# A change to a kernel

A Trainium2 kernel in raw Bass. Each change is traced through the code before it is run; then its result is given, and at the end why.

## The inputs

From the reference program:

~~~python
kernel_name = 'mk_macaron_d1_jaxref_r8_57dfd8'
~~~

The reference program's inputs, by name, type and shape:

~~~text
L0_attn_hidden_states: float32 [4, 1024, 128]
L0_attn_Wq: float32 [128, 128]
L0_attn_bq: float32 [128]
L0_attn_Wk: float32 [128, 128]
L0_attn_bk: float32 [128]
L0_attn_Wv: float32 [128, 128]
L0_attn_bv: float32 [128]
L0_attn_Wo: float32 [128, 128]
L0_attn_bo: float32 [128]
L0_ffn_gate_w: float32 [8, 128]
L0_ffn_w_gate: float32 [8, 512, 128]
L0_ffn_w_up: float32 [8, 512, 128]
L0_ffn_w_down: float32 [8, 128, 512]
~~~

## The kernel

This version passes the check below. Parts that the changes do not touch are left out, as marked.

~~~python
import numpy as np
import concourse.bass as bass
from concourse import mybir
from concourse.alu_op_type import AluOpType as ALU
from contextlib import ExitStack
F32 = mybir.dt.float32
BF16 = mybir.dt.bfloat16
I32 = mybir.dt.int32
ACT = mybir.ActivationFunctionType
AX = mybir.AxisListType
B, N, D = 4, 1024, 128
E, I = 8, 512
CAP = N // E * 2
H, HD = 16, 8
P = 128
CH = N // P
T = B * CH
IC = I // P
SH = CAP // P
HB = 2
# ... lines 21 to 29 left out
RUN = 2 * E
# ... lines 31 to 34 left out
def tables():
# ... lines 36 to 48 left out
    for i, key in enumerate([("p", 2, 0), ("p", 2, 1)] + [("f", 2, n) for n in range(5, NF)]):
        late[32 * (NQ - 2) + 20 + 2 * i] = key
    order = [("f", 0, n) for n in range(NF)]
    order += [place[at] for at in sorted(place) if at[0] < RUN]
    order += [late[at] for at in sorted(late)]
    order += [place[at] for at in sorted(place) if at[0] >= RUN]
    side = {key: i for i, key in enumerate(order)}
    behind = {(8, 20): ("p", 0, 0), (8, 23): ("p", 0, 1), (12, 20): ("p", 1, 0), (12, 23): ("p", 1, 1),
              (14, 16): ("f", 2, 0), (14, 19): ("f", 2, 1), (14, 22): ("f", 2, 2), (14, 25): ("f", 2, 3),
              (14, 29): ("f", 2, 4)}
    ring, m = {}, 0
    for q in range(NQ):
        for a in range(32):
            ring[q, a] = m
            m += 1
# ... lines 64 to 71 stand in the diff
    return place, late, side, behind, ring, m, window, win
def program(nc, t, x1, out, zd, qk, vp, md, ud, dd, rd):
    ctx = ExitStack()
    with ctx:
        def sb(name, shape, dt):
            return ctx.enter_context(nc.sbuf_tensor(name, shape, dt))
        def pb(name, shape, dt=F32):
            return ctx.enter_context(nc.psum_tensor(name, shape, dt))
        def sem(name):
            return ctx.enter_context(nc.semaphore(name))
        place, late, side, behind, ring, RINGS, window, win = tables()
        X = sb("X", [P, T, D], F32)
        mv = sb("mv", [P, T, 2], F32)
        ident = sb("ident", [P, P], F32)
        identb = sb("identb", [P, P], BF16)
# ... lines 87 to 89 left out
        veps = sb("veps", [P, T], F32)
        sd = sb("sd", [P, T], F32)
        rstd = sb("rstd", [P, T], F32)
        shift = sb("shift", [P, T], F32)
# ... lines 94 to 137 left out
        onehot = sb("onehot", [P, HB, CH, CAP], BF16)
# ... lines 139 to 148 left out
        cos = sb("cos", [P, N], F32)
        sin = sb("sin", [P, N], F32)
# ... lines 151 to 160 left out
        parts = sb("parts", [P, 2, 3, N], BF16)
        pair = sb("pair", [P, CH, 256], F32)
        Kst = [sb(f"Kst{i}", [P, 2, N], BF16) for i in range(2)]
        Qst = [sb(f"Qst{i}", [P, 2, N], BF16) for i in range(2)]
        vst = pair[:, :, :].rearrange("p x y -> p (x y)").rearrange("p (g c h k) -> p g c h k", g=4, c=CH, h=4)
        Kst.append(pair[:, 0:4, :].rearrange("p x y -> p (x y)").bitcast(BF16).rearrange("p (j n) -> p j n", j=2))
        Qst.append(pair[:, 4:8, :].rearrange("p x y -> p (x y)").bitcast(BF16).rearrange("p (j n) -> p j n", j=2))
        Vst = [sb(f"Vst{i}", [P, CH, 4, 16], F32) for i in range(3)]
        Pt = sb("Pt", [P, 4, 2, 1024], F32)
        U = [sb(f"U{i}", [P, N], F32) for i in range(3)]
        mx2 = sb("mx2", [P, 3, 4, CH, 2], F32)
        mx = sb("mx", [P, 4, CH], F32)
        onesm = sb("onesm", [P, 4, CH], F32)
        mres = sb("mres", [P, 4, CH], F32)
        mparts = sb("mparts", [P, 4, 3, CH], BF16)
# ... lines 176 to 181 stand in the diff
        ye = [ye[:, 0:4, :], ye[:, 4:8, :]]
        sg = Pt[:, 1, 0, :].rearrange("p (i n) -> p i n", i=2)
        hid = [Pt[:, 2 + i, :, :].rearrange("p a (b n) -> p (a b) n", b=2) for i in range(2)]
        pS = pb("pS", [P, 3, 512])
        pA = [pb(f"pA{i}", [P, 2, 512]) for i in range(2)]
        pO = pb("pO", [P, 512])
        pG = [pS[:, 0, :], pS[:, 1, :]]
        pU = [pS[:, 2, :], pO[:, :]]
        pI, pT = pA[0][:, 0, :], pA[0][:, 1, :]
        sidebank, pY = pA[1][:, 0, :], pA[1][:, 1, :]
        s_early = sem("early")
        s_const = sem("const")
        s_aconst = sem("aconst")
        s_x = [sem(f"x{b}") for b in range(B)]
        s_copy = sem("copy")
# ... lines 197 to 204 left out
        s_room = sem("room")
# ... lines 206 to 212 left out
        s_onehot = sem("onehot")
        s_comp = sem("comp")
# ... lines 215 to 224 left out
        s_held = sem("held")
        s_ye = sem("ye")
        s_scat = [sem(f"scat{b}") for b in range(B)]
        s_bvb = sem("bvb")
        s_wr = sem("wr")
        s_win = sem("win")
        s_winr = sem("winr")
        s_v = sem("v")
        s_vs = sem("vs")
        s_vst = sem("vst")
        s_mul = sem("mul")
        s_roped = sem("roped")
        s_hi = sem("hi")
        s_rest = sem("rest")
        s_mid = sem("mid")
# ... lines 240 to 246 stand in the diff
        s_mp = sem("mp")
        s_mx = sem("mx")
        s_rows = sem("rows")
        s_mt = sem("mt")
        s_mT = sem("mT")
        s_md = sem("md")
        s_mrow = [sem(f"mrow{i}") for i in range(3)]
        s_S = sem("S")
        s_exp = sem("exp")
        s_pv = sem("pv")
        s_U = sem("U")
        s_ust = [sem(f"ust{i}") for i in range(3)]
        s_nd = [sem(f"nd{i}") for i in range(2)]
        s_inv = sem("inv")
        s_rd = sem("rd")
# ... lines 262 to 277 left out
        def turned(i):
            b, g = i % B, 2 * (i % 2) + 1
            if i // B == 1:
                return (s_side, side["s", 1 + g] + 1) if b < 2 else (s_win, win["T", g] + 1)
# ... lines 282 to 285 left out
        def adds_before(j):
            return 256 * (j // RUN) + 32 * (j % E)
# ... lines 288 to 291 left out
        def _(sp):
# ... lines 293 to 324 left out
            for a, b in ((turn[:, :], t["turn"]), (wqT[:, :, :], t["wqkT"]), (wq[:, :, :], t["wqk"]), (bq[:, :], t["bqk"]),
                         (wv[:, :], t["wv"]), (wo[:, :], t["wo"]), (bvc[:, :], t["bv"]),
                         (bo[:, :], t["bo"].partition_broadcast(P)), (cos[:, :], t["cos"]), (sin[:, :], t["sin"])):
# ... lines 328 to 330 left out
            def store_parts(u):
                b, op = u // 2, u % 2
                sp.wait_ge(s_parts, u + 1)
                for g in range(G):
                    for r in range(2):
                        sp.dma_start(qk[op, b * G + g, r].rearrange("k p n -> p k n"),
                                     parts[32 * g + 16 * r:32 * g + 16 * r + 16, u % 2, :, :]).then_inc(s_partst[u % 2], 16)
            def store_values(b):
                if b < 2:
                    sp.wait_ge(*was_read(("s", 10 * b + 14)))
                else:
                    sp.wait_ge(s_vs, 2 * b - 2)
                sp.dma_start(vp[b * G:(b + 1) * G].rearrange("g p f -> p g f"),
                             vst.rearrange("p g c h k -> p g (c h k)")).then_inc(s_vst, 16)
            def load(q):
                k = q % 3
                if q == 0:
                    sp.wait_ge(s_partst[0], 128)
                    sp.wait_ge(s_partst[1], 128)
                    sp.wait_ge(s_vst, 16)
                    sp.wait_ge(s_rows, 6)
                if q == 2:
                    sp.wait_ge(s_vst, 16 * B)
                    sp.wait_ge(s_rows, 8)
                if q == G:
                    for i in range(2):
                        sp.wait_ge(s_partst[i], 128 * B)
                for op, dst, blocks in ((0, Qst[k], ((0, 0, 3), (3, 0, 2), (5, 0, 1))),
                                        (1, Kst[k], ((0, 0, 1), (1, 0, 1), (2, 0, 1), (3, 1, 1), (4, 1, 1), (5, 2, 1)))):
                    for r in range(2):
                        rows = qk[op][:, r].rearrange("q k (d j) n -> q (k d) (j n)", j=2)[q]
                        for block, part, n in blocks:
                            sp.dma_start(dst[64 * r + 8 * block:64 * r + 8 * (block + n), :, :].rearrange("p j n -> p (j n)"),
                                         rows[8 * part:8 * (part + n), :]).then_inc(s_ld[k], 16)
                sp.dma_start(Vst[k][:, :, :, :].rearrange("p c h k -> p (c h k)"), vp[q]).then_inc(s_ld[k], 16)
            def maxima(q):
                k = q % 3
                sp.wait_ge(s_mT, q + 1)
                sp.dma_start(md, mT[:, :]).then_inc(s_md, 16)
                sp.wait_ge(s_md, 16 * q + 16)
                for r in range(2):
                    sp.dma_start(Qst[k][64 * r + 48:64 * r + ROWS, :, :],
                                 md.rearrange("(j r t c) n -> r t j (c n)", j=2, r=2, t=3)[r]).then_inc(s_mrow[k], 16)
            def store(q):
                k = q % 3
                sp.wait_ge(s_U, 2 * q + 3)
                for h in range(4):
                    sp.dma_start(ud[q, h], U[k][32 * h:32 * h + 8, :]).then_inc(s_ust[k], 16)
                    sp.dma_start(dd[q, h:h + 1], U[k][32 * h + 8:32 * h + 9, :]).then_inc(s_ust[k], 16)
# ... lines 380 to 400 left out
            def last_group(half):
                cols = slice(half * 512, (half + 1) * 512)
                sp.wait_ge(s_U, 2 * NQ + half)
                for a, kind in ((num, 0), (den, 1)):
                    for h in range(4):
                        sp.dma_start(a[96 + 8 * h:104 + 8 * h, 1, cols],
                                     U[(NQ - 1) % 3][32 * h + 8 * kind:32 * h + 8 * kind + 8, cols]).then_inc(s_nd[1 - half], 16)
# ... lines 408 to 416 left out
                load_weights(j)
            store_values(0)
            store_parts(0)
            load_weights(15)
            store_parts(1)
            load_weights(16)
            load(0)
            load_weights(17)
            store_parts(2)
            store_values(1)
            for b in range(2, B):
                sp.wait_ge(s_scat[b], 256)
                load_x(b, x1_in)
            store_parts(3)
# ... lines 431 to 443 stand in the diff
                    load_inverse(q // 4 - 1)
                if q + 2 < NQ:
                    load(q + 2)
                if q == 13:
                    store_z(8)
                    store_z(9)
                if q + 1 < NQ:
                    maxima(q + 1)
                if q in (4, 8, 12):
                    load_results(q // 4 - 1)
                if q in (5, 9, 13):
                    store_inverse(q // 4 - 1)
                if q == 9:
                    write_out(0)
# ... lines 458 to 470 left out
        def _(pool):
            GP = nc.gpsimd
            GP.memset(ones[:, :], 1.0).then_inc(s_fill, 1)
            GP.memset(halves[:, :, :], 0.5).then_inc(s_fill, 1)
# ... lines 475 to 477 left out
            for n, (a, value) in enumerate(rows):
                GP.memset(a, value).then_inc(s_rows, 1)
# ... lines 480 to 492 left out
            def scatter(j):
                acc = x1[j // E] if j < RUN else out
# ... lines 495 to 498 left out
                for b in batches(j):
                    if j >= RUN and j % E == 0:
# ... lines 501 to 504 left out
                for k in range(HB * SH):
                    pool.indirect_dma_start(
                        acc, bass.IndirectOffsetOnAxis(rows[j % 4][:, k:k + 1], 0),
                        ye[j % 2][:, k, :], None, compute_op=ALU.add
                    ).then_inc(s_scat[batches(j)[k // SH]], 16)
            def gains(hh):
                v = vals[hh % 2][:, :, :, :].rearrange("p t e k -> p (t e) k")
                flat = lambda a: a[:, :, :].rearrange("p c r -> p (c r)")
                pool.wait_ge(s_const, 16 * 8)
                pool.wait_ge(s_affc, hh + 1)
                if hh >= 2:
                    pool.wait_ge(s_comp, E * (hh - 1))
                n = 6 * hh
                GP.tensor_tensor(half[:, :, :], affc[:, :, :], halves[:, :, :], ALU.mult).then_inc(s_vals, 1)
                pool.wait_ge(s_vals, n + 1)
                GP.tensor_copy(v[:, :, 2], flat(half)).then_inc(s_vals, 1)
                pool.wait_ge(s_vals, n + 2)
                GP.tensor_tensor(flat(res[0]), flat(half), v[:, :, 2], ALU.subtract).then_inc(s_vals, 1)
                pool.wait_ge(s_vals, n + 3)
                GP.tensor_copy(v[:, :, 3], flat(res[0])).then_inc(s_vals, 1)
                pool.wait_ge(s_vals, n + 4)
                GP.tensor_tensor(flat(res[1]), flat(res[0]), v[:, :, 3], ALU.subtract).then_inc(s_vals, 1)
# ... lines 527 to 542 stand in the diff
                GP.tensor_tensor(mparts[:, :, 0, :], mx[:, :, :], onesm[:, :, :], ALU.mult).then_inc(s_pool, 1)
                pool.wait_ge(s_pool, 3 * q + 1)
                GP.tensor_tensor(mres[:, :, :], mx[:, :, :], mparts[:, :, 0, :], ALU.subtract).then_inc(s_pool, 1)
                pool.wait_ge(s_pool, 3 * q + 2)
                GP.tensor_tensor(mparts[:, :, 1, :], mres[:, :, :], onesm[:, :, :], ALU.mult).then_inc(s_pool, 1)
                pool.wait_ge(s_pool, 3 * q + 3)
                GP.tensor_tensor(mparts[:, :, 2, :], mres[:, :, :], mparts[:, :, 1, :], ALU.subtract).then_inc(s_mp, 1)
            def add_bias(b):
                pool.wait_ge(s_zhi, B + b + 1)
                for n in range(b * CH, (b + 1) * CH):
                    last = GP.tensor_tensor(X[:, n, :], X[:, n, :], bo[:, :], ALU.add)
                last.then_inc(s_xb, 1)
            def normalise(i):
                pool.wait_ge(s_shift, i + 1)
                pool.wait_ge(*turned(i - 2))
                pool.wait_ge(s_zst, 64)
                for n in range(CH):
                    r = i % B * CH + n
                    last = GP.tensor_scalar(Z[:, i % 2 * CH + n, :], X[:, r, :], mv[:, r, 0:1], rstd[:, r:r + 1],
                                            ALU.subtract, ALU.mult)
# ... lines 563 to 568 left out
            gather(1)
            pool.wait_ge(s_aconst, 16 * 10)
            GP.tensor_tensor(bvb[:, :], ones[:, :], bvc[:, 0:1].to_broadcast([P, D]), ALU.mult).then_inc(s_bvb, 1)
            for it in range(RUN):
                if 13 <= it:
                    lowest(it - 13)
                if it in (12, 13):
                    rest(it - 12)
                if it:
                    scatter(it - 1)
                if it + 2 < RUN:
                    gather(it + 2)
                if it == 2:
                    gains(1)
                if it in (14, 15):
# ... lines 584 to 607 stand in the diff
                pool.wait_ge(s_den[b % 2], 256 * (b // 2 + 1))
                GP.tensor_tensor(num[:, b % 2, :], num[:, b % 2, :], den[:, b % 2, :], ALU.mult).then_inc(s_ctx, 1)
            for q in range(1, NQ):
# ... lines 611 to 616 stand in the diff
                    add_bias(q - 1)
                if q == 13:
                    normalise(8)
                    normalise(9)
                if q == 14:
                    gains(2)
            gather(RUN)
            gather(RUN + 1)
            for it in range(RUN, NIT):
                if it > RUN:
                    scatter(it - 1)
                if it + 2 < NIT:
                    gather(it + 2)
                if it == 19:
                    gains(3)
# ... lines 632 to 635 left out
        def _(act):
            S = nc.scalar
            def deviation(i):
                act.wait_ge(s_ve, i + 1)
                S.activation(sd[:, tiles(i)], veps[:, tiles(i)], ACT.Sqrt).then_inc(s_sd, 1)
            def normalise(i, first=0):
# ... lines 642 to 646 left out
                for n in range(first, CH):
                    r = i % B * CH + n
                    last = S.activation(Z[:, i % 2 * CH + n, :], X[:, r, :], ACT.Identity, bias=shift[:, r:r + 1], scale=rstd[:, r:r + 1])
# ... lines 650 to 652 left out
            def front(hh, n):
                key = ("f", hh, n)
                if n < 4:
                    act.wait_ge(*written(key))
                    S.activation(ZT[:, n * 512:(n + 1) * 512], sidebank, ACT.Copy).then_inc(s_room, 1)
                elif n == 4:
                    act.wait_ge(*was_read(key))
                    S.activation(lexp[:, :, :], lsub[:, :, :], ACT.Exp).then_inc(s_lexp, 1)
                elif n < 7:
                    act.wait_ge(*written(key))
                    S.activation(affT[:, (n - 5) * 512:(n - 4) * 512], sidebank, ACT.Copy).then_inc(s_room, 1)
            def values_out(u, bank):
                if u % 2 == 0 and u >= 2:
                    act.wait_ge(s_vst, 16 * (u // 2))
                if u == 0:
                    act.wait_ge(s_rows, 1)
                for g in range(G):
                    last = S.activation(vst[:, g, 4 * (u % 2):4 * (u % 2) + 4, :, 0:8],
                                        bank.rearrange("p (k g h d) -> p g k h d", k=4, g=4, h=4)[:, g], ACT.Copy)
                return last
            def high(u):
# ... lines 674 to 683 stand in the diff
                    act.wait_ge(*written(key))
                    S.activation(ZT[:, (m - 1) * 512:m * 512], sidebank, ACT.Copy).then_inc(s_room, 1)
                elif m >= 5 and (m - 5) % 5 == 4:
                    u = (m - 5) // 5
                    act.wait_ge(*written(key))
                    values_out(u, sidebank).then_inc(s_room, 1)
                    high(u)
            def between(it, k):
                key = place.get((it, k))
                if key and key[0] == "f":
                    front(key[1], key[2])
                if key and key[0] == "s":
                    setup(key[1])
                if (it, k) == (0, 0):
                    deviation(2)
# ... lines 699 to 710 left out
                if (it, k) == (12, 2):
                    middle(0)
                if (it, k) == (13, 3):
                    middle(1)
                if (it, k) == (15, 0):
                    middle(2)
# ... lines 717 to 722 left out
            def turn_tokens(j):
# ... lines 724 to 726 left out
                S.activation(xt[:, j % 2, :], pT, ACT.Copy).then_inc(s_xt, 1)
            def expert(it):
                last = it + 1 in (RUN, NIT)
                for u in range(IC):
# ... lines 731 to 734 left out
                    S.activation(sg[:, u % 2, :], pG[u % 2], ACT.Silu).then_inc(s_silu, 1)
# ... lines 736 to 746 left out
            normalise(0, 4)
            deviation(1)
            normalise(1, 4)
            for n in range(8):
                front(0, n)
            act.wait_ge(s_lexp, 1)
            S.activation(warm[:, :], sd[:, 0:8], ACT.Silu)
            turn_tokens(0)
            for it in range(RUN):
                expert(it)
            middle(3)
            def window_use(key):
                act.wait_ge(s_win, win[key] + 1)
                return pS[:, win[key] % 3, :]
# ... lines 761 to 772 stand in the diff
                values_out(u, pO[:, :]).then_inc(s_vs, 1)
            deviation(6)
            deviation(7)
            act.wait_ge(s_sd, 8)
            S.activation(warm[:, :], sd[:, 0:8], ACT.Exp)
            normalise(6)
            turned_half(0)
            turned_half(1)
            normalise(7)
            for i in range(4):
                projected(4, i)
            value_rows(4)
            turned_half(2)
            turned_half(3)
# ... lines 787 to 810 stand in the diff
            act.nop().then_inc(s_U, 1)
            def result(q, half):
                k = q % 3
                act.wait_ge(s_pv, 16 * q + 8 * half + 12)
                act.wait_ge(s_ust[k], 128 * (q // 3) + 16)
                S.activation(U[k][:, half * 512:(half + 1) * 512], pO[:, :], ACT.Copy).then_inc(s_U, 1)
            def group(q):
                k = q % 3
                for s in range(16):
                    for j in range(2):
                        act.wait_ge(s_S, 32 * q + 2 * s + j + 1)
                        act.wait_ge(s_pv, 16 * q + s + 1)
                        for r in range(2):
                            S.activation(Pt[:, s % 4, j, r * 512:(r + 1) * 512], pS[:, bank_of(k, 4 * s + 2 * j + r), :], ACT.Exp,
                                         scale=SCALE).then_inc(s_exp, 1)
                        if j and s == 1 and q:
                            result(q - 1, 1)
                        if j and s == 9:
                            result(q, 0)
                        if 4 * s + 2 * j + 2 == TURN and q + 1 < NQ:
# ... lines 831 to 843 stand in the diff
                        deviation(9)
                        act.wait_ge(s_sd, 10)
                        S.activation(warm[:, :], sd[:, 0:8], ACT.Exp)
                    if q == 13 and s == 11:
                        front(2, 4)
            for q in range(NQ):
                group(q)
            result(NQ - 1, 1)
            deviation(10)
            act.wait_ge(s_sd, 11)
            S.activation(warm[:, :], sd[:, 0:8], ACT.Silu)
            turn_tokens(RUN)
            for it in range(RUN, NIT):
                expert(it)
        @block.tensor
        def _(pe):
# ... lines 860 to 953 left out
            def compact(j):
                if j:
                    pe.wait_ge(s_idx, j)
                for b in range(HB):
                    pe.wait_ge(s_onehot, 2 * j + b + 1)
                    for s in range(SH):
                        for c in range(CH):
                            last = M.matmul(pI[:, (b * SH + s) * 5:(b * SH + s + 1) * 5],
                                            onehot[:, b, c, s * P:(s + 1) * P], valsE[:, c * HB + b, :],
                                            start=(c == 0), stop=(c == CH - 1))
                last.then_inc(s_comp, 1)
# ... lines 965 to 992 left out
            def expert(it):
                first, last = it in (0, RUN), it + 1 in (RUN, NIT)
# ... lines 995 to 1002 left out
                if it % RUN < RUN - 2 and it != 22:
# ... lines 1004 to 1024 left out
            for it in range(RUN):
# ... lines 1026 to 1035 left out
            def turn_maxima(q, bank):
                pe.wait_ge(s_mp, q)
                return M.transpose(pS[0:96, bank, 0:64].bitcast(BF16), mparts[:, :, :, :].rearrange("p h t c -> p (h t c)"),
                                   identb[:, :])
            def window_use(key):
                n = win[key]
                if n >= 3:
                    pe.wait_ge(s_winr, n - 2)
                bank = pS[:, n % 3, :]
                if key[0] == "T":
                    g = key[1]
                    pe.wait_ge((s_zlo, s_zhi)[g % 2], 7 + g // 2)
                    for k in range(4):
                        last = M.transpose(bank[:, k * P:(k + 1) * P], Z[:, 4 * g + k, :], ident[:, :])
                elif key[0] == "PR":
                    u, i = key[1:]
                    b, op = u // 2, u % 2
                    if i == 0:
                        pe.wait_ge(s_winr, win["T", 2 * (b - 2) + 1] + 1)
                    last = project(op, (wq, wr)[i // 2], 2 * (b - 2) + i % 2, bank)
                else:
                    pe.wait_ge(s_mp, 1)
                    last = turn_maxima(1, n % 3)
                    last.then_inc(s_mt, 1)
                    pe.nop().then_inc(s_win, 1)
                    return
                last.then_inc(s_win, 1)
                if key[0] == "PR" and key[2] == 3:
                    u = key[1]
                    if u > 4:
                        pe.wait_ge(s_vs, u - 4)
                    project_values(u, pO[:, :]).then_inc(s_v, 1)
            pe.wait_ge(s_hid, 4 * RUN)
            pe.wait_ge(s_idx, RUN)
            pe.wait_ge(s_xt, RUN)
            pe.wait_ge(s_ye, RUN)
            pe.wait_ge(*was_read(("s", 24)))
            pe.nop().then_inc(s_mt, 1)
            pe.wait_ge(s_ld[0], LD)
            for a in range(32 + EARLY):
                q = a // 32
                if a == 32:
                    pe.wait_ge(s_ld[1], LD)
                piece(q, a % 32)
                if (q, a % 32) in window:
# ... lines 1081 to 1087 stand in the diff
                if a == 0:
                    pe.wait_ge(s_exp, 64 * q + 4 * s + 6)
                    if s % 8 == 0:
                        pe.wait_ge(s_U, 2 * q + s // 8 + 1)
                cols = slice(256 * a, 256 * a + 256)
                for h in range(4):
                    last = M.matmul(pO[32 * h:32 * h + 16, cols], Vst[k][:, s % 8, h, :],
                                    Pt[:, s % 4, h // 2, (h % 2) * 512 + 256 * a:(h % 2) * 512 + 256 * a + 256],
                                    start=(s % 8 == 0 and a == 0), stop=(s % 8 == 7), tile_position=(0, 32 * h),
                                    skip_group_check=True)
                if a:
                    last.then_inc(s_pv, 1)
            def group(q):
                k = q % 3
                pe.wait_ge(s_mrow[k], 32 * (q // 3) + 32)
# ... lines 1103 to 1105 left out
                for s in range(16):
# ... lines 1107 to 1109 left out
                    for j in range(2):
                        n = 4 * s + 2 * j
                        pe.wait_ge(s_exp, 64 * q + (n + 2 if n == TURN else n + 1))
                        for r in range(2):
                            last = M.matmul(pS[:, bank_of(k, n + r), :], Kst[k][64 * r:64 * r + ROWS, j, (s % 8) * P:(s % 8 + 1) * P],
                                            Qst[k][64 * r:64 * r + ROWS, j, (s // 8) * 512:(s // 8 + 1) * 512], start=True, stop=True)
                        last.then_inc(s_S, 1)
                        if n + 2 == TURN and q + 1 < NQ:
                            pe.wait_ge(s_exp, 64 * q + TURN)
                            turn_maxima(q + 2, (65 * k + TURN) % 3).then_inc(s_mt, 1)
# ... lines 1120 to 1125 left out
                        at = 32 * q + 2 * s + j
                        if at in late:
                            if late[at] == ("p", 2, 0):
                                pe.wait_ge(s_Ar, RINGS + 2)
                            use(late[at])
                        if at == 32 * NQ - 4:
                            compact(RUN)
# ... lines 1133 to 1137 left out
            compact(RUN + 1)
            turn_tokens(RUN)
            pe.wait_ge(s_exp, 64 * NQ + 2)
            pe.wait_ge(s_U, 2 * NQ + 1)
            for it in range(RUN, NIT):
                expert(it)
        @block.vector
        def _(dve):
# ... lines 1146 to 1153 left out
            def moments(i):
# ... lines 1155 to 1167 left out
                V.tensor_scalar(veps[:, tiles(i)], mv[:, tiles(i), 1], EPS, None, ALU.add).then_inc(s_ve, 1)
            def scale_and_shift(i):
                dve.wait_ge(s_sd, i + 1)
                link(V.reciprocal(rstd[:, tiles(i)], sd[:, tiles(i)]))
                V.scalar_tensor_tensor(shift[:, tiles(i)], mv[:, tiles(i), 0], -1.0, rstd[:, tiles(i)], ALU.mult, ALU.mult).then_inc(s_shift, 1)
            def compare(r, candidate):
                scan = mark(V.tensor_scalar(ge[:, :], affT[:, :], candidate.bitcast(F32), None, ALU.is_ge, ALU.add,
# ... lines 1175 to 1181 left out
            def front(hh, n):
# ... lines 1183 to 1189 left out
                elif n == 4:
                    logits = bank[:, 0:HT * E].rearrange("p (t e) -> p t e", e=E)
                    link(V.reduce_max(lmax[:, :], logits, AX.X))
                    V.tensor_tensor(lsub[:, :, :], logits, lmax[:, :].unsqueeze(2).to_broadcast([P, HT, E]),
                                    ALU.subtract).then_inc(signal_read(key), 1)
# ... lines 1195 to 1203 left out
                elif n < 8 + ROUNDS:
                    r = n - 8
                    V.tensor_scalar(step[:, :], bank[:, 0:1], float(1 << (3 * (ROUNDS - 1 - r))), None, ALU.mult).then_inc(signal_read(key), 1)
# ... lines 1207 to 1210 left out
                    else:
                        link(V.tensor_tensor(thr[:, :], thr[:, :], step[:, :], ALU.bitwise_or))
                        at = thr[:, :].bitcast(F32)
                        V.tensor_scalar(gt[:, :], affE[:, :], at, None, ALU.is_gt, ALU.add, accum_out=cgt[:, :])
                        V.tensor_scalar(eq[:, :], affE[:, :], at, None, ALU.is_equal, ALU.add, accum_out=ceq[:, :]).then_inc(s_cnt, 1)
                elif n == 8 + ROUNDS:
                    V.tensor_scalar(need[:, :], bank[:, 0:1], -1.0, float(CAP), ALU.mult, ALU.add)
                    V.tensor_copy(eqoff[:, :], bank[:, 1:2]).then_inc(signal_read(key), 1)
                    dve.wait_ge(*was_read(key))
                    link(V.tensor_tensor_scan(eqrank[:, :], ones[:, :], eq[:, :], eqoff[:, :], ALU.mult, ALU.add))
                    link(V.scalar_tensor_tensor(seleq[:, :], eqrank[:, :], need[:, :], eq[:, :], ALU.is_le, ALU.mult))
                    V.scalar_tensor_tensor(sel[:, :], gt[:, :], 1.0, seleq[:, :], ALU.mult, ALU.add,
                                           accum_out=csel[:, :]).then_inc(s_cnt, 1)
                elif n == 9 + ROUNDS:
                    V.tensor_copy(seloff[:, :], bank[:, 0:1]).then_inc(signal_read(key), 1)
                    dve.wait_ge(*was_read(key))
                    link(V.tensor_tensor_scan(rank[:, :], ones[:, :], sel[:, :], seloff[:, :], ALU.mult, ALU.add))
                    V.tensor_tensor(slotp[:, :], rank[:, :], sel[:, :], ALU.mult).then_inc(s_slotp, 1)
                else:
                    V.tensor_scalar(slotT[hh % 2][:, :, :].rearrange("p t e -> p (t e)"), bank[:, 0:P], -1.0, None,
                                    ALU.add).then_inc(signal_read(key), 1)
                    dve.wait_ge(*was_read(key))
            def affinities(hh):
# ... lines 1234 to 1237 left out
                for b in range(HB):
                    ts = slice(b * CH, (b + 1) * CH)
                    last = V.tensor_tensor(aff[:, :, :, b * E:(b + 1) * E],
                                           lexp[:, ts, :].unsqueeze(2).to_broadcast([P, CH, 8, E]),
                                           lrec[:, ts].unsqueeze(2).unsqueeze(3).to_broadcast([P, CH, 8, E]), ALU.mult)
                last.then_inc(s_aff, 1)
                for b in range(HB):
                    ts = slice(b * CH, (b + 1) * CH)
                    last = V.tensor_tensor(affc[:, :, b * E:(b + 1) * E], lexp[:, ts, :],
                                           lrec[:, ts].unsqueeze(2).to_broadcast([P, CH, E]), ALU.mult)
# ... lines 1248 to 1253 left out
            def onehots(quarter):
                b = quarter // 2
                for c in range(4 * (quarter % 2), 4 * (quarter % 2) + 4):
                    last = V.tensor_scalar(onehot[:, b, c, :], slots[:, :], slotE[:, c * HB + b:c * HB + b + 1], None, ALU.is_equal)
                if quarter % 2:
                    last.then_inc(s_onehot, 1)
            def pick(j):
                r = j % 4
                dve.wait_ge(s_comp, j + 1)
# ... lines 1263 to 1266 left out
                V.tensor_tensor(idx[r][:, :], picked[r][:, :, 0], picked[r][:, :, 1], ALU.add).then_inc(s_idx, 1)
                if j >= NIT - E:
                    V.scalar_tensor_tensor(idxo[r][:, :], picked[r][:, :, 0], float(HB * N), picked[r][:, :, 1], ALU.add, ALU.add)
                link(V.tensor_tensor(gsum[:, :], picked[r][:, :, 2], picked[r][:, :, 3], ALU.add))
                link(V.tensor_tensor(gain[r][:, :], gsum[:, :], picked[r][:, :, 4], ALU.add))
            def outputs(j):
# ... lines 1273 to 1276 left out
                for k in range(HB * SH):
                    last = V.tensor_scalar(ye[j % 2][:, k, :], pY[:, k * D:(k + 1) * D], gain[j % 4][:, k:k + 1], None, ALU.mult)
                last.then_inc(s_ye, 1)
            def hidden(it, u):
# ... lines 1281 to 1285 left out
                V.tensor_tensor(hid[it % 2][:, u, :], sg[:, u % 2, :], pU[u % 2], ALU.mult).then_inc(s_hid, 1)
            def setup(m):
                key = ("s", m)
                if m == 0:
# ... lines 1290 to 1292 left out
                    V.tensor_tensor(bo[:, :], bo[:, :], sidebank[:, 384:512], ALU.add).then_inc(s_room, 1)
                    dve.wait_ge(*was_read(key))
                    dve.nop().then_inc(s_wr, 1)
# ... lines 1296 to 1301 left out
                if i == 0 and u >= 2:
                    dve.wait_ge(s_rest, u - 1)
                if i == 2 and u >= 2:
                    dve.wait_ge(s_parts, u - 1)
                bias, angle = ((bq, cos), (br, sin))[i // 2]
                V.scalar_tensor_tensor(scr[:, 2 * (i // 2) + u % 2, cols], sidebank, bias[:, op:op + 1], angle[:, cols],
                                       ALU.add, ALU.mult).then_inc(s_room, 1)
                if i == 3:
                    dve.wait_ge(*was_read(key))
                    add_products(u)
            def add_products(u):
                V.tensor_tensor(scr[:, u % 2, :], scr[:, u % 2, :], scr[:, 2 + u % 2, :], ALU.add).then_inc(s_roped, 1)
            def add_to_x(b, g):
# ... lines 1315 to 1318 left out
                V.tensor_tensor(xs, xs, bank_of_use(key).rearrange("p (k d) -> p k d", k=4), ALU.add).then_inc(signal_read(key), 1)
# ... lines 1320 to 1322 left out
            def context(b, half):
                cols = slice(half * 512, (half + 1) * 512)
                V.tensor_tensor(num[:, b % 2, cols], num[:, b % 2, cols], den[:, b % 2, cols], ALU.mult).then_inc(s_ctx, 1)
# ... lines 1326 to 1332 left out
            def between(it, k):
                key = place.get((it, k))
# ... lines 1335 to 1360 left out
            def expert(it):
                end = RUN if it < RUN else NIT
                first = it in (0, RUN)
# ... lines 1364 to 1406 left out
            for n in range(4):
                last = V.tensor_scalar(Z[:, n, :], X[:, n, :], mv[:, n, 0:1], rstd[:, n:n + 1], ALU.subtract, ALU.mult)
# ... lines 1409 to 1411 left out
            for n in range(CH, CH + 4):
                last = V.tensor_scalar(Z[:, n, :], X[:, n, :], mv[:, n, 0:1], rstd[:, n:n + 1], ALU.subtract, ALU.mult)
# ... lines 1414 to 1420 left out
            for it in range(RUN):
                expert(it)
            outputs(RUN - 1)
            def piece(q, a):
                k, j, c, half = q % 3, a // 16, (a // 2) % 8, a % 2
                dve.wait_ge(s_A, ring[q, a] + 1)
                V.reduce_max(mx2[:, k, 2 * j:2 * j + 2, c, half], pA[ring[q, a] % 2][:, :, :], AX.X).then_inc(s_Ar, 1)
            def largest(q):
                dve.wait_ge(s_Ar, ring[q, 31] + 3)
                dve.wait_ge(s_mt, q + 1)
                V.tensor_tensor(mx[:, :, :], mx2[:, q % 3, :, :, 0], mx2[:, q % 3, :, :, 1], ALU.max).then_inc(s_mx, 1)
            def among(q, a):
                if (q, a) in behind:
                    use(behind[q, a])
                if (q, a) == (0, 12):
# ... lines 1436 to 1451 stand in the diff
                    V.reciprocal(dens[:, :], dens[:, :]).then_inc(s_inv, 1)
                if (q, a) == (9, 2):
                    moments(8)
                if (q, a) == (13, 2):
                    moments(9)
                if (q, a) == (13, 20):
                    scale_and_shift(8)
                    scale_and_shift(9)
                if (q, a) == (15, 6):
                    affinities(2)
            dve.nop().then_inc(s_Ar, 2)
            for q in range(NQ):
                for a in range(32):
                    piece(q, a)
                    among(q, a)
                largest(q)
            for at in sorted(late):
                use(late[at])
                if late[at] == ("p", 2, 1):
                    moments(10)
            first_experts(RUN)
            for it in range(RUN, NIT):
                expert(it)
            outputs(NIT - 1)
def constants():
# ... lines 1477 to 1487 left out
    cos, sin, turn = np.ones(shape, np.float32), np.zeros(shape, np.float32), np.zeros((P, P), np.float32)
    for k in range(3):
        cos[:, :, 2 * k:2 * k + 2] = np.cos(angle[k])
        sin[:, :, 2 * k:2 * k + 2] = np.sin(angle[k])
# ... lines 1492 to 1494 left out
    return {
        "ident": np.eye(P, dtype=np.float32),
        "identb": np.eye(P, dtype=np.float32).astype(bf),
        "cos": cos.reshape(P, N),
        "sin": sin.reshape(P, N),
# ... lines 1500 to 1509 left out
def kernel(**inputs):
# ... lines 1511 to 1513 left out
    arrays = {
        "x": inputs["L0_attn_hidden_states"].reshape(B * N, D),
        "gate_t": inputs["L0_ffn_gate_w"].T,
# ... lines 1517 to 1520 left out
        "wqkT": np.stack([by_dim(inputs["L0_attn_Wq"]).T, by_dim(inputs["L0_attn_Wk"]).T], 1),
# ... lines 1522 to 1539 left out
~~~

## The check

Each version is built for the chip and then run in the instruction-level simulator with its race detector on. The run must end, and the outputs must be finite and agree with the reference within bounds. A version can fail by a data race, a semaphore race, a deadlock, NaN or inf, wrong values, a read of memory that it has not written, or a refusal by the build. The simulator fills memory that was never written with NaN and refuses most reads of bytes that still belong to an earlier tile.

## Change 1, to the kernel above

~~~diff
--- before.py
+++ after.py
@@ -64,8 +64,8 @@
             if (q, a) in behind:
                 ring[behind[q, a]] = m
                 m += 1
-    window = {(0, 20): ("T", 0), (0, 21): ("T", 1), (0, 26): ("T", 2), (0, 27): ("T", 3), (1, 2): ("m",)}
-    for u, at in ((4, 22), (5, 28), (6, 36), (7, 40)):
+    window = {(0, 20): ("T", 0), (0, 21): ("T", 1), (0, 26): ("T", 2), (0, 27): ("T", 3), (1, 4): ("m",)}
+    for u, at in ((4, 22), (5, 28), (6, 32), (7, 37)):
         for i in range(4):
             window[divmod(at + i, 32)] = ("PR", u, i)
     win = {window[at]: i for i, at in enumerate(sorted(window))}
@@ -176,6 +176,9 @@
         mT = sb("mT", [96, P], BF16)
         scr = sb("scr", [P, 4, N], F32)
         num, den = scr[:, 0:2, :], scr[:, 2:4, :]
+        room = onehot[:, :, :, :].rearrange("p b c s -> p (b c s)").bitcast(F32).rearrange("p (i n) -> p i n", i=2)
+        pairs = {4: (scr[:, 0, :], scr[:, 2, :]), 5: (scr[:, 1, :], scr[:, 3, :]), 6: (room[:, 0, :], room[:, 1, :]),
+                 7: (U[1][:, :], U[2][:, :])}
         dens = sb("dens", [P, P], F32)
         xt = Pt[:, 0, 0, :].rearrange("p (i n) -> p i n", i=2)
         ye = Pt[:, 0, 1, :].rearrange("p (k d) -> p k d", d=D)
@@ -240,7 +243,6 @@
         s_parts = sem("parts")
         s_partst = [sem(f"partst{i}") for i in range(2)]
         s_ld = [sem(f"ld{i}") for i in range(3)]
-        s_pO = sem("pO")
         s_pool = sem("pool")
         s_A = sem("A")
         s_Ar = sem("Ar")
@@ -431,13 +433,13 @@
             load(1)
             store_values(2)
             maxima(0)
+            store_values(3)
             store_parts(4)
+            load(2)
             store_parts(5)
-            store_values(3)
-            load(2)
+            maxima(1)
             store_parts(6)
             store_parts(7)
-            maxima(1)
             for q in range(1, NQ):
                 store(q - 1)
                 if q in (6, 10, 14):
@@ -527,16 +529,21 @@
                 pool.wait_ge(s_vals, n + 5)
                 GP.tensor_copy(v[:, :, 4], flat(res[1])).then_inc(s_vals, 1)
             def rest(u):
+                a, b = pairs.get(u, (scr[:, u % 2, :], scr[:, 2 + u % 2, :]))
                 pool.wait_ge(s_hi, u + 1)
-                GP.tensor_tensor(scr[:, 2 + u % 2, :], scr[:, u % 2, :], parts[:, u % 2, 0, :], ALU.subtract).then_inc(s_rest, 1)
+                GP.tensor_tensor(b, a, parts[:, u % 2, 0, :], ALU.subtract).then_inc(s_rest, 1)
             def lowest(u):
+                b = pairs[u][1] if u in pairs else scr[:, 2 + u % 2, :]
                 pool.wait_ge(s_mid, u + 1)
-                GP.tensor_tensor(parts[:, u % 2, 2, :], scr[:, 2 + u % 2, :], parts[:, u % 2, 1, :], ALU.subtract).then_inc(s_parts, 1)
-            def products(u):
-                pool.wait_ge(s_winr, win["PR", u, 1] + 1)
-                GP.tensor_tensor(scr[:, u % 2, :], scr[:, u % 2, :], cos[:, :], ALU.mult).then_inc(s_mul, 1)
-                pool.wait_ge(s_winr, win["PR", u, 3] + 1)
-                GP.tensor_tensor(scr[:, 2 + u % 2, :], scr[:, 2 + u % 2, :], sin[:, :], ALU.mult).then_inc(s_mul, 1)
+                GP.tensor_tensor(parts[:, u % 2, 2, :], b, parts[:, u % 2, 1, :], ALU.subtract).then_inc(s_parts, 1)
+            def product(u, i):
+                a = pairs[u][i]
+                pool.wait_ge(s_winr, win["PR", u, 2 * i + 1] + 1)
+                GP.tensor_tensor(a, a, (cos, sin)[i][:, :], ALU.mult).then_inc(s_mul, 1)
+            def add_products(u):
+                a, b = pairs[u]
+                pool.wait_ge(s_mul, 2 * (u - 3))
+                GP.tensor_tensor(a, a, b, ALU.add).then_inc(s_roped, 1)
             def maxima(q):
                 pool.wait_ge(s_mx, q + 1)
                 pool.wait_ge(s_mt, q + 1)
@@ -584,24 +591,29 @@
                     rest(it - 12)
             scatter(RUN - 1)
             lowest(3)
-            products(4)
-            products(5)
+            product(4, 0)
+            product(4, 1)
+            add_products(4)
+            product(5, 0)
             maxima(0)
+            product(5, 1)
+            add_products(5)
             rest(4)
+            product(6, 0)
+            product(6, 1)
             lowest(4)
-            products(6)
-            rest(5)
-            lowest(5)
-            products(7)
-            rest(6)
-            lowest(6)
+            add_products(6)
             pool.wait_ge(s_vst, 16 * B)
-            pool.wait_ge(s_parts, 7)
             for r in range(2):
                 GP.memset(Kst[2][64 * r + 32:64 * r + 64, :, :], -1.0).then_inc(s_rows, 1)
                 pool.wait_ge(s_rows, 7 + r)
-            rest(7)
-            lowest(7)
+            product(7, 0)
+            rest(5)
+            product(7, 1)
+            lowest(5)
+            add_products(7)
+            rest(6)
+            lowest(6)
             pool.wait_ge(s_wr, 1)
             def context(b):
                 pool.wait_ge(s_nd[b % 2], 32 * (b // 2 + 1))
@@ -611,6 +623,9 @@
                 if q == 15:
                     context(2)
                 maxima(q)
+                if q == 1:
+                    rest(7)
+                    lowest(7)
                 if q in (7, 11):
                     context(q // 4 - 1)
                 if q <= B:
@@ -674,10 +689,10 @@
                 act.wait_ge(s_roped, u + 1)
                 if u >= 2:
                     act.wait_ge(s_partst[u % 2], 128 * (u // 2))
-                S.activation(parts[:, u % 2, 0, :], scr[:, u % 2, :], ACT.Copy).then_inc(s_hi, 1)
+                S.activation(parts[:, u % 2, 0, :], pairs[u][0] if u in pairs else scr[:, u % 2, :], ACT.Copy).then_inc(s_hi, 1)
             def middle(u):
                 act.wait_ge(s_rest, u + 1)
-                S.activation(parts[:, u % 2, 1, :], scr[:, 2 + u % 2, :], ACT.Copy).then_inc(s_mid, 1)
+                S.activation(parts[:, u % 2, 1, :], pairs[u][1] if u in pairs else scr[:, 2 + u % 2, :], ACT.Copy).then_inc(s_mid, 1)
             def setup(m):
                 key = ("s", m)
                 if 1 <= m < 5:
@@ -761,12 +776,14 @@
             def turned_half(g):
                 S.activation(ZT[:, g * 512:(g + 1) * 512], window_use(("T", g)), ACT.Copy).then_inc(s_winr, 1)
             def projected(u, i):
-                if i == 0:
+                if u < 6 and i == 0:
                     act.wait_ge(s_rest, u - 1)
-                if i == 2:
+                if u < 6 and i == 2:
                     act.wait_ge(s_parts, u - 1)
+                if u == 6 and i == 0:
+                    act.wait_ge(s_comp, RUN)
                 bias = (bq, br)[i // 2]
-                S.activation(scr[:, 2 * (i // 2) + u % 2, i % 2 * 512:(i % 2 + 1) * 512], window_use(("PR", u, i)), ACT.Identity,
+                S.activation(pairs[u][i // 2][:, i % 2 * 512:(i % 2 + 1) * 512], window_use(("PR", u, i)), ACT.Identity,
                              bias=bias[:, u % 2:u % 2 + 1]).then_inc(s_winr, 1)
             def value_rows(u):
                 act.wait_ge(s_v, u - 3)
@@ -787,24 +804,19 @@
             for i in range(4):
                 projected(5, i)
             value_rows(5)
+            for i in range(4):
+                projected(6, i)
+            value_rows(6)
             high(4)
             act.wait_ge(s_mt, 2)
             S.activation(mT[:, :], window_use(("m",))[0:96, 0:64].bitcast(BF16), ACT.Copy).then_inc(s_mT, 1)
             act.wait_ge(s_mT, 1)
             act.nop().then_inc(s_winr, 1)
-            projected(6, 0)
-            projected(6, 1)
+            for i in range(4):
+                projected(7, i)
+            value_rows(7)
+            high(5)
             middle(4)
-            projected(6, 2)
-            projected(6, 3)
-            value_rows(6)
-            high(5)
-            projected(7, 0)
-            projected(7, 1)
-            middle(5)
-            projected(7, 2)
-            projected(7, 3)
-            value_rows(7)
             act.nop().then_inc(s_exp, 2)
             for k in range(3):
                 act.nop().then_inc(s_ust[k], 16)
@@ -831,13 +843,15 @@
                             act.wait_ge(s_mt, q + 3)
                             act.wait_ge(s_md, 16 * q + 16)
                             S.activation(mT[:, :], pS[0:96, (65 * k + TURN) % 3, 0:64].bitcast(BF16), ACT.Copy).then_inc(s_mT, 1)
-                    if q == 0 and s == 1:
+                    if q == 0 and s == 8:
+                        middle(5)
+                    if q == 0 and s == 9:
                         high(6)
-                    if q == 0 and s == 3:
+                    if q == 0 and s == 13:
+                        high(7)
+                    if q == 0 and s == 15:
                         middle(6)
-                    if q == 0 and s == 4:
-                        high(7)
-                    if q == 0 and s == 6:
+                    if q == 1 and s == 5:
                         middle(7)
                     if q == 12 and s == 1:
                         deviation(8)
@@ -1081,7 +1095,6 @@
                     window_use(window[q, a % 32])
             pe.wait_ge(s_winr, len(win))
             pe.wait_ge(s_vs, 4)
-            pe.wait_ge(s_pO, 1)
             pe.nop().then_inc(s_pv, 4)
             def values(q, s, a):
                 k = q % 3
@@ -1436,16 +1449,10 @@
                     moments(6)
                 if (q, a) == (0, 13):
                     moments(7)
-                if (q, a) == (0, 16):
+                if (q, a) == (0, 14):
                     scale_and_shift(6)
+                if (q, a) == (0, 15):
                     scale_and_shift(7)
-                at = {(0, 30): 4, (1, 3): 5, (1, 13): 6, (1, 18): 7}.get((q, a))
-                if at:
-                    dve.wait_ge(s_mul, 2 * (at - 3))
-                    add_products(at)
-                if (q, a) == (1, 11):
-                    dve.wait_ge(s_vs, 4)
-                    V.memset(pO[:, :], 0.0).then_inc(s_pO, 1)
                 if q in (6, 10, 14) and a == 12:
                     b = q // 4 - 1
                     dve.wait_ge(s_nd[b % 2], 32 * (b // 2 + 1))
~~~

### Trace

1. Hunks in order.
 - `tables`: "m" moves from (1,2) to (1,4), PR6 from 36 to 32, PR7 from 40 to 37.
 - Allocation: `room` is an F32 view of `onehot`. `pairs` gives two [P,1024] operands for u = 4..7: `scr`, `room`, `U[1]`/`U[2]`.
 - Semaphore `s_pO` is removed.
 - SP: `store_values(3)`, `load(2)` and `maxima(1)` move earlier among `store_parts(4..7)`.
 - Pool helpers: `rest`/`lowest` use `pairs`; `products` is split into `product`; `add_products` comes to Pool (`s_mul`, `s_roped`).
 - Pool order: rewritten; `rest(7)`, `lowest(7)` go behind `maxima(1)`.
 - ACT: `high`, `middle`, `projected` use `pairs`; PR6 runs before "m", PR7 after it; `projected(6,0)` waits `s_comp`.
 - ACT group: `middle(5)` at s=8, `high(6)` s=9, `high(7)` s=13, `middle(6)` s=15, `middle(7)` at q=1, s=5.
 - PE: the `s_pO` wait goes.
 - DVE: `scale_and_shift` moves to slots 14 and 15; `add_products` for u ≥ 4 and the `pO` memset go.

2. Window numbering. Sorted: T0, T1 at 20, 21; PR4 22-25; T2, T3 26, 27; PR5 28-31; PR6 32-35; "m" 36; PR7 37-40. No position repeats, giving indices 0..20 with "m" = 16. ACT consumes T0, T1, PR4, T2, T3, PR5, PR6, "m", PR7: the same order. A use n waits `s_winr` n-2, so three banks rotate correctly.

3. Is `room` the right size and free? `onehot` has 2·8·256 = 4096 bf16 = 8192 bytes, hence 2048 F32 = 2×1024. `act.wait_ge(s_comp, RUN)` demands sixteen increments, the last from `compact(15)`, so its readers are finished before ACT writes. Later one-hots belong to the second run; a chain through `store_parts(6)`, `load(4)` (`s_partst` 512), PE and DVE's `s_A` separates them from `lowest(6)`. Closed.

4. Are `U[1]`, `U[2]` free? The printed writer is `result(q)`: U[1] from group 1, s=9, U[2] from group 2, s=9. `middle(7)` sits at group 1, s=5, and waits `s_rest` 8, so `rest(7)` has read U[1]. `lowest(7)` reads U[2] ahead of Pool's `maxima(2)`. The Trainium skill's page on TensorE calls GPSIMD strict FIFO per Q7, and the GPSIMD reference says completion needs all eight cores. PE's wait for `s_mp` 3 in group 1 therefore covers that read. Any alias of U in left-out lines cannot be judged.

5. Does removing `V.memset(pO[:, :], 0.0)` expose unwritten rows? `values` writes partitions 32h..32h+15 only, while `result` reads all of `pO`. `project_values(u, pO[:, :])` earlier fills `pO`, and ACT reads it whole in `values_out`. Stores take rows 32h..32h+8, or 32h..32h+15 for the last group. `start` clears the bits per bank and quadrant. PE's `pe.wait_ge(s_vs, 4)` still orders the last reader before the new writes. Closed.

6. Counts on Pool. `product` increments `s_mul` in order 4,4,5,5,6,6,7,7; `add_products` waits 2, 4, 6, 8, each after its pair. `s_roped` reaches 4 from DVE before Pool adds its fifth, because `lowest(3)` follows `high(3)`, which waited for 4. All operands are SBUF, legal for GPSIMD. Closed.

7. ACT before the group loop. `values_out(6)` waits `s_vst` 48, which `store_values(2)` supplies once `s_vs` is 2; that is issued on SP before `maxima(0)`. `high(4)` needs `s_roped` 5 from `add_products(4)`. "m" needs `s_mp` 1; Pool's `maxima(0)` stands after `product(5,0)`, which needs index 9 released. `high(5)` needs `add_products(5)`, and `middle(4)` needs `rest(4)`. None needs a group step. Closed.

8. SP. `load(2)` needs `s_vst` 64 and `s_rows` 8; Pool's memsets need `lowest(4)` and `add_products(6)`, and `lowest(4)` needs `middle(4)`, all before ACT's groups. Closed. `store_parts(5)` needs `middle(5)` at group 0, s=8; PE issues group 0 once `maxima(0)` has delivered.

9. Now Pool against ACT in group 0. Pool's program order is `rest(5)`, `product(7,1)`, `lowest(5)`, `add_products(7)`, `rest(6)`, `lowest(6)`, `pool.wait_ge(s_wr, 1)`, then `for q in range(1, NQ)` with `maxima(1)`.
 - `lowest(5)` waits `s_mid` 6: `middle(5)`, s=8.
 - `rest(6)` waits `s_hi` 7: `high(6)`, s=9.
 - `lowest(6)` executes `pool.wait_ge(s_mid, u + 1)`, that is 7. The increments are `middle(0..3)` before the window phase, `middle(4)`, `middle(5)`, then `middle(6)`. The seventh comes only at `if q == 0 and s == 15:`.

10. Does anything ACT meets before `middle(6)` need Pool's `maxima(1)`? In group 0, at `4 * s + 2 * j + 2 == TURN`, ACT runs `act.wait_ge(s_mt, q + 3)`, that is `s_mt` 3. The increments are PE's nop (1), the "m" transpose (2), and PE's `turn_maxima(q + 2, ...)` in group 0 (3). That call does `pe.wait_ge(s_mp, q)` with argument 2, so it waits `s_mp` 2. `s_mp` rises once per Pool `maxima`, so 2 means `maxima(1)`.

11. Can the unseen value of TURN avoid the cycle? The TURN test is inside the `for j` loop; `middle(6)` follows that loop in the s=15 trip. The largest value of 4s+2j+2 is 64, at s=15, j=1, still ahead of `middle(6)`. If TURN matched nothing, `s_mT` would never reach 2 and SP's `maxima(1)` would hang, which the passing version excludes. So every usable TURN puts the wait first.

12. The cycle: ACT waits `s_mt` 3; PE waits `s_mp` 2; Pool waits `s_mid` 7; the seventh `s_mid` is behind ACT's wait. Formerly `middle(6)` and `middle(7)` came at s=3 and s=6, so Pool could reach `maxima(1)` once those ran.

13. Remaining place: `middle(7)` at group 1, s=5 needs `rest(7)` behind `maxima(1)`. It would be satisfiable, since PE needs `load(3)` only at slot 20 if EARLY is 12, as `late` suggests; it is never reached.

14. Weighing. The new aliases and the `pO` memset removal close on the printed lines. The cycle of ACT, PE and Pool in group 0 holds on every schedule, with SP then stuck at `maxima(1)`. The forecast is a hang.

Verdict before the run: it deadlocks (chance of passing: 4 in 100).

### Result

The version failed with a semaphore race.

~~~text
SemaphoreRace: PE (I-6924) increments semaphore 146:win from 16 to 17 and is not ordered after Activation (I-2757)'s wait for it >= 15, which can be met by PE (I-6906) (incremented it to 15) and also by this update: on hardware the wait may pass after either.
~~~

## Trying a fix

The message names PE's update from 16 to 17: use 16, "m", whose `pe.nop().then_inc(s_win, 1)` runs when matmuls of uses 14 and 15 may still be unfinished. The wait for 15 is ACT's for PR(6,2). "m" waits only `s_winr` 14, and `s_mp` 1 orders little: `maxima(0)` formerly followed all of `products(5)`, hence twelve releases and "m" at index 12. The change moved it behind `product(5, 0)` and "m" behind PR6. The nop needs sixteen releases; a wait there leaves the transpose undelayed. Steps 9 to 12 also hold: `lowest(6)` before `maxima(1)` waits for `middle(6)`, closing a cycle. `rest(6)`, tied to `high(6)`, has a similar dependence. Both belong behind `maxima(1)`, before `rest(7)`; this needs no guess at TURN, unlike moving `middle(6)`.

~~~diff
--- before.py
+++ after.py
@@ -613,6 +613,4 @@
             lowest(5)
             add_products(7)
-            rest(6)
-            lowest(6)
             pool.wait_ge(s_wr, 1)
             def context(b):
@@ -625,4 +623,6 @@
                 maxima(q)
                 if q == 1:
+                    rest(6)
+                    lowest(6)
                     rest(7)
                     lowest(7)
@@ -1072,4 +1072,5 @@
                     last = turn_maxima(1, n % 3)
                     last.then_inc(s_mt, 1)
+                    pe.wait_ge(s_winr, n)
                     pe.nop().then_inc(s_win, 1)
                     return
~~~

ACT releases uses 0 to 15 before "m", so the new wait is satisfiable and follows every earlier `s_win` wait. Pool reaches `maxima(1)` after `lowest(5)`, fed by `middle(5)` at s=8; `middle(6)` at s=15 then gets `rest(6)`. Counts keep their order. Remaining risks are a TURN below s=8, left-out aliases of `U`, and `store_parts(7)` finishing late for `load(3)`. These leave a moderate chance of a second fault. Chance of passing: 70 in 100.

The patched version failed with a data race.

~~~text
RaceCondition: Serialization hazard (Pool instruction with Q7 core 2 writing SBUF partitions 32-47 then Pool instruction with Q7 core 0 writing SBUF partitions 32-47): the earlier instruction is Pool instruction #177 and engine Pool is only synchronized with Pool instructions through #175 when the current instruction issues; two Q7 cores both reading, or both writing, the same 16 SBUF partitions at the same time can corrupt data and hang the Pool engine (seen on trn2 hardware). Make the Pool engine wait for the earlier instruction's completion before it issues the current one.
Earlier instruction:
I-1543 :  PL TensorTensor wait:S[mul]>=6 out=[dt.float32@onehot_set:[[2048, 128], [1, 1024]]] in=[dt.float32@onehot_set:[[2048, 128], [1, 1024]], dt.float32@onehot_set+1024:[[2048, 128], [1, 1024]]] op=AluOpType.add  update:S[roped]++1
Current instruction:
[cut]
~~~

### A second try, on top of the first

The `s_win` message is gone, and an earlier slip in Pool's order shows; no group step is confirmed yet. The current instruction is cut; likely it is the first `GP.memset(Kst[2][64 * r + 32:64 * r + 64, :, :], -1.0)`, whose cores count from partition 32, so core 0 writes 32-47. The earlier one, #177, is `add_products(6)`: `room[:, 0, :]` plus `room[:, 1, :]`, after `s_mul` 6, with core 2 writing 32-47. Its own wait covers Pool through #175, `product(6, 1)`; `lowest(4)` is #176. The change removed `pool.wait_ge(s_parts, 7)`, which stood there after `lowest(6)`, and `s_vst` says nothing of #177. Pool must wait for #177's increment: four from DVE, then `add_products(4)`, (5), (6), so `s_roped` 7. The loop's `s_rows` waits cover both memsets.

~~~diff
--- before.py
+++ after.py
@@ -605,4 +605,5 @@
             add_products(6)
             pool.wait_ge(s_vst, 16 * B)
+            pool.wait_ge(s_roped, 7)
             for r in range(2):
                 GP.memset(Kst[2][64 * r + 32:64 * r + 64, :, :], -1.0).then_inc(s_rows, 1)
~~~

The wait is on Pool's own completed add, whose operands need nothing issued after it, so it cannot hang; the eighth `s_roped` increment follows the wait. In-order cores make #176 complete as well. The other printed Pool operands of this stretch start at partition 0. Still untested are group 0 with the moved `rest(6)` and `lowest(6)`, and aliases in left-out lines, so a further fault stays possible. Chance of passing: 73 in 100.

The patched version passed the check.

The run confirms that both reported hazards are gone, with nothing said of a chip, where the patched version was not run. The patch cures them. Moving `lowest(6)` removes the cycle of steps 9 to 12, but no run tested that hunk alone; moving `rest(6)` too is a margin for an unprinted TURN. The first try named only a TURN below s=8 as a risk, but one met in the s=8 trip would hang as well, since `middle(5)` follows the `j` loop; the pass rules out both. PE gives up reaching the nop before ACT releases PR6. A PE wait for `s_mt` 2 before the nop is another place to mend, which no run tried.

## Why change 1 failed

The Trainium skill's page on PSUM gives the first rule: a nop runs on the sequencer, which waits only for dispatch, so its increment can overtake matmuls in flight. Before the change the same nop was harmless: Pool's `maxima(0)` came after ACT's last wait for an earlier use, and PE waited for it through `s_mp` 1.

The GPSIMD reference gives the second: consecutive Pool instructions are no barrier between Q7 cores. The cores are counted from the operand's start partition, so a full-height operand and one that starts at partition 32 put two cores on the same 16 partitions. Before the change, Pool's own wait on `s_parts` stood between them. The message's current instruction is cut, so that it is the first memset is inferred from core 0 writing partitions 32-47, and the pass with a wait just before it agrees.

On a chip ACT could read a `pS` bank before its projection is finished, by the PSUM page's rule; not run.

The trace in hindsight. Step 2 went wrong. It matched the order of uses and closed with "three banks rotate correctly", assuming that every `s_win` increment is a completion signal; it never quoted the nop. Step 7 even held the missing piece: `maxima(0)` now follows `product(5,0)`, which needs only index 9 released.

Steps 6 and 8 checked counts and dependencies on Pool, but not which partitions two neighbouring instructions start at. The diff shows `pool.wait_ge(s_parts, 7)` removed before the memsets, and no step asked what else it ordered.

The cycle of steps 9 to 12 still follows from the printed lines. The messages neither confirm nor deny it. The patched version does not have it, since `lowest(6)` now comes after `maxima(1)`. Step 14 ranked the hang first without looking for a race met earlier, in the window phase. Step 13's value for EARLY was a guess.

To carry over. When a change reorders the uses of a counting semaphore, find every increment carried by a nop and check that it is ordered behind the waits for earlier counts or behind the completed increments that those waits count, because a nop does not signal that earlier matmuls have completed. When it removes a wait on Pool or reorders Pool's instructions, check whether instructions with no completion wait between them start at different partitions and so put two cores on the same 16.
